# A change to a kernel

A Trainium2 kernel in raw Bass. Each change is traced through the code before it is run; then its result is given, and at the end why.

## The inputs

From the reference program:

~~~python
kernel_name = 'mk_vit_tower_cls_d2_tok_img768_r4_ea8677'
~~~

The reference program's inputs, by name, type and shape:

~~~text
x: float32 [32, 3, 96, 96]
cls_tok: float32 [1, 1, 192]
L0_tok_W: float32 [768, 192]
L0_tok_b: float32 [192]
L0_tok_positions: float32 [1, 192, 14, 14]
L0_tok_cls_embedding: float32 [1, 1, 192]
L0_attn_A_w1: float32 [192, 384]
L0_attn_A_b1: float32 [384]
L0_attn_A_w2: float32 [384, 16]
L0_attn_A_b2: float32 [16]
L0_attn_B_w1: float32 [192, 384]
L0_attn_B_b1: float32 [384]
L0_attn_B_w2: float32 [384, 16]
L0_attn_B_b2: float32 [16]
L0_attn_C_w1: float32 [192, 384]
L0_attn_C_b1: float32 [384]
L0_attn_C_w2: float32 [384, 16]
L0_attn_C_b2: float32 [16]
L0_attn_d_w1: float32 [192, 192]
L0_attn_d_b1: float32 [192]
L0_attn_d_w2: float32 [192, 192]
L0_attn_d_b2: float32 [192]
L0_attn_D_param: float32 [192]
L0_attn_log_dt: float32 [192]
L0_ffn_Wr: float32 [8, 192]
L0_ffn_Wi: float32 [8, 768, 192]
L0_ffn_bi: float32 [8, 768]
L0_ffn_Wo: float32 [8, 192, 768]
L0_ffn_bo: float32 [8, 192]
L1_attn_down_W: float32 [192, 96]
L1_attn_down_b: float32 [96]
L1_attn_up_W: float32 [96, 192]
L1_attn_up_b: float32 [192]
L1_attn_f_in_W: float32 [96, 384]
L1_attn_f_conv_w: float32 [192, 4]
L1_attn_f_conv_b: float32 [192]
L1_attn_f_xproj_W: float32 [192, 56]
L1_attn_f_dt_W: float32 [24, 192]
L1_attn_f_dt_b: float32 [192]
L1_attn_f_A_log: float32 [192, 16]
L1_attn_f_D: float32 [192]
L1_attn_f_out_W: float32 [192, 96]
L1_attn_f_ln_g: float32 [96]
L1_attn_f_ln_b: float32 [96]
L1_attn_b_in_W: float32 [96, 384]
L1_attn_b_conv_w: float32 [192, 4]
L1_attn_b_conv_b: float32 [192]
L1_attn_b_xproj_W: float32 [192, 56]
L1_attn_b_dt_W: float32 [24, 192]
L1_attn_b_dt_b: float32 [192]
L1_attn_b_A_log: float32 [192, 16]
L1_attn_b_D: float32 [192]
L1_attn_b_out_W: float32 [192, 96]
L1_attn_b_ln_g: float32 [96]
L1_attn_b_ln_b: float32 [96]
L1_ffn_router_w: float32 [8, 192]
L1_ffn_router_b: float32 [8]
L1_ffn_expert_w: float32 [8, 192, 192]
L1_ffn_expert_b: float32 [8, 192]
~~~

## The kernel

This version passes the check below. Parts that the changes do not touch are left out, as marked.

~~~python
import numpy as np
import concourse.bass as bass
from concourse import mybir
from contextlib import ExitStack
BATCH, SEQ, D = 32, 38, 192
GROUPS = 4
IMG = BATCH // GROUPS
T = IMG * SEQ
HALF = T // 2
GRID = 6
NP = GRID * GRID
KP, PDIM = 6, 128
DM, DR = 128, 64
PK = T + HALF
NSEQ = PK // SEQ
NS = 16
FB = 128 // NS
QB = 2
MAIN_BLOCKS, FEAT_BLOCKS = DM // FB, D // FB
# ... lines 20 to 25 stand in the diff
BN, RANK = 96, 24
TILES, TW = 3, 102
STARTS = (0, 101, 202)
EPS = 1e-5
A_MIN, A_MAX = 1e-13, 3e22
RESTART = 1e16
PAIRS = GROUPS * TILES * TW * 2
CAP_BLOCKS = -(-GROUPS * TILES * TW // 128)
BLOCKS = (PAIRS + EXPERTS * 127) // 128
assert BLOCKS % 3 == 0
SCATTERS = 16 * (2 * TILES + 1)
M_CHAIN = 17
NBLK = 128
def _layout(widths):
    at, out = 0, {}
    for name, width in widths:
        out[name] = (at, width)
        at += width
# ... lines 44 to 50 stand in the diff
]
W128 = [
    ("ident", 128), ("gsum", 128 + MAIN_BLOCKS - 1), ("gsumr", 128 + DR + REST_BLOCKS - 1), ("d_w2", PAD), ("rank", EXPERTS),
    ("r_w", EXPERTS), ("eoff", EXPERTS), ("blk", CAP_BLOCKS), ("below", EXPERTS * EXPERTS), ("bid", BLOCKS), ("tri", TW),
    ("down", BN), ("down_b", 1), ("up", D), ("up_b", 2),
]
for _d in "fb":
    W128 += [(_d + "in_x", PAD), (_d + "in_z", PAD), (_d + "taps", 4 * PAD), (_d + "cb", 2), (_d + "xdt", RANK), (_d + "xb", NBLK), (_d + "xc", NBLK),
             (_d + "xdt_r", RANK), (_d + "xb_r", NBLK), (_d + "xc_r", NBLK), (_d + "dtw", PAD), (_d + "dtb", 2),
             (_d + "Dp", 2), (_d + "out", BN), (_d + "out_r", BN), (_d + "lng", 2)]
W128 += [("er_w", EXPERTS), ("er_b", 1), ("eb", D), ("ew", EXPERTS * D), ("ewp", EXPERTS // 2 * D), ("end", DR)]
ATA, C128A = _layout(W128A)
AT, C128 = _layout(W128)
W64A = [("m1_w", 1344), ("blank", DR)]
# ... lines 65 to 70 left out
    def __init__(self, sem, per_group, start=0):
        self.sem, self.per_group, self.start = sem, per_group, start
    def after(self, g, k):
        return g * self.per_group + (self.start + k)
# ... lines 75 to 78 left out
def vit_tower(nc, x_p, c128a, c64a, c128, c64, ex_m, ex_r, ex_b, out_m, out_r):
    fp32, bf16, i32, u32 = mybir.dt.float32, mybir.dt.bfloat16, mybir.dt.int32, mybir.dt.uint32
    ALU, ACT, AX = mybir.AluOpType, mybir.ActivationFunctionType, mybir.AxisListType
    with ExitStack() as ctx:
        def sb(name, shape, dt=fp32):
            return ctx.enter_context(nc.sbuf_tensor(name, shape, dt))
        def sem(name):
            return ctx.enter_context(nc.semaphore(name))
        def sig(name, per_group):
            return Signal(sem(name), per_group)
        CM = sb("CM", [128, C128])
        CR = sb("CR", [128, C64])
        ones_d = sb("ones_d", [128, 128])
        ones_bn = sb("ones_bn", [BN, BN])
        eps_col = sb("eps_col", [128, 1])
        posb_m = sb("posb_m", [128, NP])
        posb_r = sb("posb_r", [DR, NP])
# ... lines 96 to 98 left out
        WX = sb("WX", [128, 3, FFN + FT * D + FT])
        WXR = sb("WXR", [128, 3, FFN])
        WXB = sb("WXB", [128, 3, D])
        CMA = WX[:, :, :].rearrange("p b n -> p (b n)")[:, 0:C128A]
        CRA = WX[:, :, :].rearrange("p b n -> p (b n)")[:, C128A:C128A + C64A]
        assert C128A + C64A <= 3 * (FFN + FT * D + FT)
        def cm(name, a=0, b=None, p=128, p0=0):
            buf, (at, width) = (CMA, ATA[name]) if name in ATA else (CM, AT[name])
            return buf[p0:p, at + a:at + (width if b is None else b)]
# ... lines 108 to 110 left out
        def halves(name, of=None):
# ... lines 112 to 114 left out
        P, M, Q = Stage(), Stage(), Stage()
# ... lines 116 to 135 left out
        def scan_buffers(s, name):
            s.V = sb(name + "_V", [NBLK, T])
            s.R = sb(name + "_R", [NBLK, T])
            s.DL = sb(name + "_DL", [128, PK])
            s.UP = sb(name + "_UP", [128, PK])
            s.OM = sb(name + "_OM", [128, PK])
            s.WV = sb(name + "_WV", [128, PK])
            s.TM = sb(name + "_TM", [128, PK])
# ... lines 144 to 147 left out
        M.Cm, M.Cr, M.VE, M.RS, M.SQm, M.SQr, M.SQrK = Q.Cm, Q.Cr, Q.VE, Q.RS, Q.SQm, Q.SQr, Q.SQrK
        gate_buffers(M, "m")
        gate_buffers(Q, "q")
        M.ACCK = sb("m_ACC", [128, TILES * D + DR])
        M.ACC = M.ACCK[:, 0:TILES * D].rearrange("p (t n) -> p t n", t=TILES)
# ... lines 153 to 155 left out
        xp = sb("xp", [128, KP, IMG * NP])
# ... lines 157 to 162 left out
        ZS = sb("ZS", [128, PK])
# ... lines 164 to 166 left out
        dAK, BBK = (sb(x, [128, SLOTS * QB * T]) for x in ("dA", "BB"))
        aP = sb("aP", [128, 2, 2, PK])
# ... lines 169 to 179 left out
        dAq, BBq = (x[:, :].rearrange("p (a b t) -> p a b t", a=SLOTS, b=QB) for x in (dAK, BBK))
# ... lines 181 to 191 left out
        ZERO = WXR[:, :, :].rearrange("p b n -> p (b n)")[:, 0:CAP_BLOCKS * EXPERTS * D // 8]
# ... lines 193 to 196 left out
        for s, src, z, ur, gr in ((FW, Q, ZS[:, :], P.Xr, HIDr),
                                  (BW, P, aP[:, 1, 0, :], P.Xm[0:DR, :], HID[0:DR, 2, :])):
            s.DL, s.UP, s.OM, s.WV, s.TM = src.DL, src.UP, src.OM, src.WV, src.TM
# ... lines 200 to 206 left out
        HBm, HBr = HID[:, 0, :], HID[0:DR, 1, :]
        PS = ctx.enter_context(nc.psum_tensor("PS", [128, 8, 512], fp32))
        Y_BANK = (3, 0)
        MEAN_BANK, ROUTE_BANK = 4, 7
        HIDDEN_ORDER = (9, 10, 0, 1, 2, 3, 4, 5, 6, 7, 8)
        HIDDEN_BANKS = (5, 6)
        X_BANK, Z_BANK, L_BANK, Q_BANK, QR_BANK = 6, 5, 5, 7, 4
        AFTER_BANK, BW_BANK = Y_BANK, (1, 2)
        slots_d = nc.dram_tensor("slots_d", [EXPERTS * CAP_BLOCKS * 128, D], fp32, kind="Internal").ap()
        outs_d = nc.dram_tensor("outs_d", [BLOCKS * 128, D], fp32, kind="Internal").ap()
        gates_d = nc.dram_tensor("gates_d", [EXPERTS, T], fp32, kind="Internal").ap()
        rows_d = nc.dram_tensor("rows_d", [2, 2, D, T], fp32, kind="Internal").ap()
        h_md = nc.dram_tensor("h_md", [GROUPS, DM, T], fp32, kind="Internal").ap()
# ... lines 220 to 226 stand in the diff
        s_block = [sem(f"s_block{i}") for i in range(3)]
        s_wide = [sem(f"s_wide{i}") for i in range(3)]
        s_narrow = [sem(f"s_narrow{i}") for i in range(3)]
        out_rows = [sem(f"out_rows{i}") for i in range(3)]
        h_loaded, keep_loaded, gathered = sig("h_loaded", 32), sig("keep_loaded", 16), sig("gathered", 16 * 2 * TILES)
        stored, out_free = sig("stored", 32), sig("out_free", 1)
        negA_bounded, prep_pool, prep_act = sem("negA_bounded"), sem("prep_pool"), sem("prep_act")
        blank = sem("blank")
        BLANKS = 18
        def norm_signals(s, n, count):
            s.ln_mean, s.ln_var = sig(n + "_ln_mean", count), sig(n + "_ln_var", count)
            s.ln_centred, s.ln_squares = sig(n + "_ln_centred", 2 * count), sig(n + "_ln_squares", 2 * count)
            s.ln_log, s.ln_rstd, s.ln_x = sig(n + "_ln_log", count), sig(n + "_ln_rstd", count), sig(n + "_ln_x", count)
        def gate_signals(s, n):
            s.logits_mm, s.logits_ready, s.logits_T = sig(n + "_logits_mm", 1), sig(n + "_logits_ready", 1), sig(n + "_logits_T", 1)
            s.gap_ready, s.ratio_ready = sig(n + "_gap_ready", 1), sig(n + "_ratio_ready", 1)
        norm_signals(P, "p", 1)
        norm_signals(M, "m", 1)
        for s, was in ((L, M), (Q, P)):
            s.ln_mean, s.ln_var, s.ln_centred, s.ln_squares = (later(x) for x in (was.ln_mean, was.ln_var, was.ln_centred, was.ln_squares))
            s.ln_log, s.ln_rstd, s.ln_x = later(was.ln_log), later(was.ln_rstd), later(was.ln_x)
        gate_signals(M, "m")
# ... lines 249 to 255 stand in the diff
        P.rows_written, rows_written = both_passes("rows_written", 96)
        P.landed, landed = zip(*(both_passes(f"landed{i}", 32 * QSTEPS // SLOTS) for i in range(SLOTS)))
        (P.b_times_w, b_times_w), (P.decay_ready, decay_ready) = (both_passes(x, QSTEPS) for x in ("b_times_w", "decay_ready"))
        P.scanned, q_scanned = both_passes("q_scanned", QSTEPS)
        P.product, q_product = both_passes("q_product", QSTEPS)
# ... lines 261 to 267 stand in the diff
        xtok_mm, xtok_copied = sig("xtok_mm", 2), sig("xtok_copied", 2)
        scan_out = sig("scan_out", 1)
        pair_ready, ranks_mm, slots_ready = sig("pair_ready", 1), sig("ranks_mm", 1), sig("slots_ready", 1)
        table, table_ready = sem("table"), sem("table_ready")
        t_mm, xt_copied, wide_mm, gelu_ready = sig("t_mm", 1), sig("xt_copied", 1), sig("wide_mm", 2), sig("gelu_ready", 2)
        narrow_mm, y_copied = sig("narrow_mm", 1), sig("y_copied", 1)
        rows_ready, rows_chain, mixed = sig("rows_ready", 1), sig("rows_chain", 3), sig("mixed", TILES)
        final = Signal(sem("final"), 1, start=1)
        tok_mm = sig("tok_mm", 2)
        hid_mm, hid_ready = sig("hid_mm", 11), sig("hid_ready", 11)
        a_mm, b1_mm, c1_mm = sig("a_mm", 1), sig("b1_mm", 1), sig("c1_mm", 1)
        a_ready, b1_ready, c1_ready = sig("a_ready", 1), sig("b1_ready", 1), sig("c1_ready", 1)
        delta_mm, delta_ready, packed_x = sig("delta_mm", 1), sig("delta_ready", 1), sig("packed_x", 1)
        ap_ready, b_times_a = sig("ap_ready", QSTEPS), sig("b_times_a", QSTEPS)
# ... lines 282 to 295 left out
        def seqs(ap):
            return ap.rearrange("p (s t) -> p s t", t=SEQ)
        PARTS = [(slice(0, 128), slice(0, T), slice(0, T), slice(0, DM)),
                 (slice(0, DR), slice(T, PK), slice(0, HALF), slice(DM, D)),
                 (slice(DR, 128), slice(T, PK), slice(HALF, T), slice(DM, D))]
        MAIN_REST = (slice(0, T), slice(T, PK))
# ... lines 302 to 329 left out
        def landings(k, c):
            return k * (QSTEPS // SLOTS) + c // SLOTS + 1
        def follower(i, p):
            return (i, p + 1) if p < 2 else (i + 1, 0)
        def previous(i, p):
            return (i, p - 1) if p else (i - 1, 2)
        def is_end(b):
            return isinstance(b, int) and b == BLOCKS - 1
        def early(b, n):
            return isinstance(b, int) and b < n
        def is_first(g):
            return isinstance(g, int) and g == 0
        def is_last(g):
            return isinstance(g, int) and g == GROUPS - 1
# ... lines 344 to 350 stand in the diff
                sp.dma_start(CM[:, a:b], c128[:, a:b]).then_inc(s_const[i], 16)
                a, b = SEG64[i], SEG64[i + 1]
# ... lines 353 to 360 stand in the diff
                    sp.dma_start(rows_d[p % 2, kind, 0:DM, :], x[:, 0:T]).then_inc(P.rows_written.sem, 16)
                    sp.dma_start(rows_d[p % 2, kind, DM:D, 0:HALF], x[0:DR, T:PK]).then_inc(P.rows_written.sem, 16)
                    sp.dma_start(rows_d[p % 2, kind, DM:D, HALF:T], x[DR:128, T:PK]).then_inc(P.rows_written.sem, 16)
            def fill_slot(k, c, slot, signal):
                for kind, ring in enumerate((dAq, BBq)):
                    rows, per, j = rows_d[k, kind, 0:DM, :], MAIN_BLOCKS, c * QB
                    if j >= MAIN_BLOCKS:
                        rows, per, j = rows_d[k, kind, DM:D, :], REST_BLOCKS, j - MAIN_BLOCKS
                    rows = rows.rearrange("(i j) t -> i j t", j=per)[:, j:j + QB, :].rearrange("i j t -> i (j t)")
                    sp.dma_start(ring[:, slot].rearrange("p b t -> p (b t)"),
                                 rows.unsqueeze(0).broadcast_to([NS, FB, QB * T])).then_inc(signal.sem, 16)
            def read_first_rows(s, c):
                if s or c >= SLOTS:
                    sp.wait_ge(P.scanned.sem, P.scanned.after(s, c - SLOTS + 1))
                fill_slot(s % 2, c, c % SLOTS, P.landed[c % SLOTS])
            def first(s, p, m):
                if s is not None:
                    sp.wait_ge(P.rows_written.sem, P.rows_written.after(s, 96))
                for c in range(QSTEPS):
                    if c == 5:
                        if m is not None:
                            sp.wait_ge(scan_out.sem, scan_out.after(m, 1))
                            sp.dma_start(h_md[m], M.Hm[:, :]).then_inc(h_stored.sem, 16)
                            sp.dma_start(h_rd[m], M.Hr[:, :]).then_inc(h_stored.sem, 16)
                        if follows(p) is not None:
                            sp.wait_ge(tok_mm.sem, tok_mm.after(p, 2))
                            sp.dma_start(xp[:, :, :], x_p[p + 1]).then_inc(s_x, 16)
                    if c == QSTEPS - 1 and p is not None:
# ... lines 389 to 394 stand in the diff
                return sp.value_load(tab_expert[0:1, bass.ds(b, 1)], min_val=0, max_val=EXPERTS - 1)
            def load_wide(expert, p):
                sp.dma_start(WX[:, p, 0:WI], ex_m[bass.ds(expert, 1), :, 0:WI].rearrange("e p n -> p (e n)")).then_inc(s_wide[p], 16)
                sp.dma_start(WXR[DR:128, p, :], ex_r[bass.ds(expert, 1), :, :].rearrange("e p n -> p (e n)")).then_inc(s_wide[p], 16)
            def load_narrow(expert, p):
                sp.dma_start(WX[:, p, WI:], ex_m[bass.ds(expert, 1), :, WI:].rearrange("e p n -> p (e n)")).then_inc(s_narrow[p], 16)
                sp.dma_start(WXB[:, p, :], ex_b[bass.ds(expert, 1), :, :].rearrange("e p n -> p (e n)").broadcast_to([128, D])).then_inc(s_narrow[p], 16)
            def place_of(b):
                return sp.value_load(tab_rows[0:1, bass.ds(b, 1)], min_val=0, max_val=EXPERTS * CAP_BLOCKS - 1)
            def load_rows(place, p):
                sp.dma_start(XB[:, p, :], slots_d.rearrange("(a r) n -> a r n", r=128)[bass.ds(place, 1), :, :].rearrange("a r n -> r (a n)")).then_inc(s_block[p], 16)
            def load_block(i, p):
                b = 3 * i + p
                place, expert = place_of(b), expert_of(b)
# ... lines 409 to 417 left out
            sp.wait_ge(s_zero, 128)
# ... lines 419 to 448 left out
            def write_rows(g, k):
                sp.wait_ge(Q.w_ready.sem, Q.w_ready.after(g, k + 1))
                for kind, x in enumerate((DIRS[k].DL, DIRS[k].WV)):
                    sp.dma_start(rows_d[k, kind, 0:DM, :], x[:, 0:T]).then_inc(rows_written.sem, 16)
                    sp.dma_start(rows_d[k, kind, DM:D, 0:HALF], x[0:DR, T:PK]).then_inc(rows_written.sem, 16)
                    sp.dma_start(rows_d[k, kind, DM:D, HALF:T], x[DR:128, T:PK]).then_inc(rows_written.sem, 16)
            def rows_there(g, k):
                sp.wait_ge(rows_written.sem, rows_written.after(g, 96 * (k + 1)))
            def read_rows(g, k, c):
                n, slot = k * QSTEPS + c, c % SLOTS
                if n >= SLOTS or not is_first(g):
                    sp.wait_ge(q_scanned.sem, q_scanned.after(g, n - SLOTS + 1))
# ... lines 461 to 502 left out
        def _(pool):
            pool.sem_inc(out_free.sem, 1)
            nc.gpsimd.memset(ones_d[:, :], 1.0 / D)
# ... lines 506 to 511 left out
            def decay_step(s, c):
                slot = c % SLOTS
# ... lines 514 to 528 left out
            def first(s, p, m):
                for c in range(QSTEPS):
# ... lines 531 to 538 left out
                    if m is not None and c == 9:
                        pool.wait_ge(s_zero, 128)
# ... lines 541 to 598 left out
        def _(act):
            act.wait_ge(s_const[0], 64)
# ... lines 601 to 605 left out
            nc.scalar.activation(posb_m[:, :], cm("posm"), ACT.Identity, bias=cm("tok_b", 0, 1))
            nc.scalar.activation(posb_r[:, :], cm("posr", p=DR), ACT.Identity, bias=cm("tok_b", 1, 2, p=DR)).then_inc(prep_act, 1)
# ... lines 608 to 615 left out
            def log_of(s, rows, bank, log):
                nc.scalar.activation(s.VE[0:rows, :], PS[0:rows, bank, 0:T], ACT.Ln, bias=eps_col[0:rows, :]).then_inc(log.sem, 1)
# ... lines 618 to 620 left out
            def both_rstd(p, m):
                parts = [(s, g, bank) for s, g, bank in ((M, m, ROUTE_BANK), (P, p, MEAN_BANK)) if g is not None]
                for s, g, bank in parts:
                    act.wait_ge(s.ln_var.sem, s.ln_var.after(g, 1))
                    nc.scalar.activation(s.VE[:, :], PS[:, bank, 0:T], ACT.Ln, bias=eps_col[:, :]).then_inc(s.ln_log.sem, 1)
# ... lines 626 to 636 left out
            def logits(s, g, bank, bias):
                act.wait_ge(s.logits_mm.sem, s.logits_mm.after(g, 1))
                kw = {} if bias is None else {"bias": bias}
# ... lines 640 to 643 left out
            def hidden(g, first, last):
                for i in range(first, last):
# ... lines 646 to 648 left out
                    nc.scalar.activation(dst, PS[0:rows, HIDDEN_BANKS[i % 2], 0:T], ACT.Silu,
                                         bias=cm("m1_b", j, j + 1, p=rows)).then_inc(hid_ready.sem, 1)
            def inputs(g, k):
                d, s = "fb"[k], DIRS[k]
                act.wait_ge(in_mm.sem, in_mm.after(g, 2 * k + 1))
                nc.scalar.activation(s.ZS, PS[:, Z_BANK, 0:PK], ACT.Silu)
                act.wait_ge(in_mm.sem, in_mm.after(g, 2 * k + 2))
                for h, cols in enumerate(MAIN_REST):
                    nc.scalar.activation(s.UP[:, cols], PS[:, X_BANK, cols], ACT.Silu, bias=cm(d + "cb", h, h + 1))
                nc.scalar.activation(s.URr[:, 0:HALF], PS[0:DR, X_BANK, T:PK], ACT.Silu, bias=cm(d + "cb", 1, 2, p=DR))
                nc.scalar.activation(s.URr[:, HALF:T], PS[DR:128, X_BANK, T:PK], ACT.Silu, bias=cm(d + "cb", 1, 2, p0=DR)).then_inc(u_ready.sem, 1)
# ... lines 660 to 662 left out
            def raw_steps(g, k):
# ... lines 664 to 667 left out
                for h, cols in enumerate(MAIN_REST):
                    nc.scalar.activation(DIRS[k].DL[:, cols], PS[:, Z_BANK, cols], ACT.Identity, bias=cm(d + "dtb", h, h + 1))
                    last = nc.scalar.activation(DIRS[k].TM[:, cols], PS[:, Z_BANK, cols], ACT.Abs, bias=cm(d + "dtb", h, h + 1))
                last.then_inc(dt_raw.sem, 1)
            def step_logs(g, k, out):
# ... lines 673 to 679 left out
                if g is not None:
                    act.wait_ge(exp_dt.sem, exp_dt.after(g, k + 1))
                    if k or not is_first(g):
                        act.wait_ge(Q.w_ready.sem, Q.w_ready.after(g, k))
                    nc.scalar.activation(LZ, s.OM[:, :], ACT.Ln, bias=1.0).then_inc(log_dt_ready.sem, 1)
                if out is not None:
                    power_of(Q, BN, bn_log, bn_rstd, *out)
            def q_decay(g, k, c):
                slot = c % SLOTS
# ... lines 689 to 699 left out
                    q_decay(g + 1, 0, c - QSTEPS)
            def p_decay(g, c):
                if c == 0:
                    act.wait_ge(a_ready.sem, a_ready.after(g, 1))
                if g or c >= EXPS:
                    act.wait_ge(b_times_a.sem, b_times_a.after(g, c - EXPS + 1))
                    act.wait_ge(ap_ready.sem, ap_ready.after(g, c - EXPS + 1))
                for i in range(QB):
                    j = c * QB + i
                    last = nc.scalar.activation(EXq[:, c % EXPS, i, :], AS[g % 2][:, :], ACT.Exp, scale=neg_dtq[:, j:j + 1])
                last.then_inc(P.decay_ready.sem, 1)
            def output(g, k):
                act.wait_ge(out_mm.sem, out_mm.after(g, k + 1))
                nc.scalar.activation(DIRS[k].YT, PS[0:BN, AFTER_BANK[k], 0:T], ACT.Copy).then_inc(out_copied.sem, 1)
# ... lines 714 to 719 stand in the diff
                        p_decay(s, n + AHEAD)
                    elif p is not None and n + AHEAD >= QSTEPS:
                        p_decay(p, n + AHEAD - QSTEPS)
                    if n == 2:
                        if p is not None:
                            squares(P, p, 0)
                        if m is not None:
                            squares(M, m, 0)
                    if n == 3:
                        both_rstd(p, m)
                    if n == 4:
                        if m is not None:
                            logits(M, m, ROUTE_BANK, None)
                        if p is not None:
                            hidden(p, 0, 4)
                    if n == 5 and p is not None:
                        act.wait_ge(P.ln_x.sem, P.ln_x.after(p, 1))
                        if s is not None:
                            act.wait_ge(P.w_ready.sem, P.w_ready.after(s, 1))
# ... lines 739 to 752 stand in the diff
                        if p is not None:
                            act.wait_ge(a_mm.sem, a_mm.after(p, 1))
                            nc.scalar.activation(AS[p % 2][:, :], PS[:, HIDDEN_BANKS[1], 0:T], ACT.Abs, bias=cm("m2_b", 0, 1)).then_inc(a_ready.sem, 1)
                            act.wait_ge(b1_mm.sem, b1_mm.after(p, 1))
                            nc.scalar.activation(PS[:, BW_BANK[p % 2], 0:T], PS[:, BW_BANK[p % 2], 0:T], ACT.Identity, bias=cm("m2_b", 1, 2)).then_inc(b1_ready.sem, 1)
                            act.wait_ge(c1_mm.sem, c1_mm.after(p, 1))
                            nc.scalar.activation(CS[p % 2][:, :], PS[:, HIDDEN_BANKS[0], 0:T], ACT.Identity, bias=cm("m2_b", 2, 3)).then_inc(c1_ready.sem, 1)
                    if n == 8 and m is not None:
                        act.wait_ge(xtok_mm.sem, xtok_mm.after(m, 1))
                        act.wait_ge(scatter_free.sem, scatter_free.after(m, 1))
                        nc.scalar.activation(XTOK[0:TW, 0:2, :], PS[0:TW, MEAN_BANK, 0:2 * D].rearrange("p (t n) -> p t n", n=D), ACT.Copy).then_inc(xtok_copied.sem, 1)
                        act.wait_ge(xtok_mm.sem, xtok_mm.after(m, 2))
                        nc.scalar.activation(XTOK[0:TW, 2, :], PS[0:TW, MEAN_BANK, 0:D], ACT.Copy).then_inc(xtok_copied.sem, 1)
            first_pass(act, first)
            def gelus(i, p):
# ... lines 768 to 770 left out
                for h in range(2):
                    act.wait_ge(wide_mm.sem, wide_mm.after(b, h + 1))
                    for j in range(HALF_FT):
                        f = h * HALF_FT + j
                        last = nc.scalar.activation(HX[:, p, f, :], PS[:, WIDE_BANK + 2 * p + h, j * 128:(j + 1) * 128], ACT.Gelu,
                                                    bias=WX[:, p, FFN + f:FFN + f + 1])
# ... lines 777 to 805 left out
            def part_b(g, tail, nxt):
                for n in range(QSTEPS):
# ... lines 808 to 820 left out
                    if nxt is not None:
                        if n == 3:
                            act.wait_ge(bott_mm.sem, bott_mm.after(nxt, 1))
                            nc.scalar.activation(hb(0), seqs(PS[0:BN, L_BANK, 0:T]), ACT.Identity, bias=cm("down_b", p=BN)).then_inc(bott_ready.sem, 1)
# ... lines 825 to 842 left out
            act.wait_ge(s_const[2], 32)
            second_pass(act, part_a, part_b)
        @block.vector
        def _(dve):
            for part in (CRA[DR:128, :], CR[DR:128, :], P.HrK[DR:128, :], P.XrK[DR:128, :], P.SQrK[DR:128, :], HIDrK[DR:128, :],
# ... lines 848 to 850 left out
                nc.vector.memset(part, 0.0).then_inc(blank, 1)
            dve.wait_ge(blank, BLANKS)
            dve.wait_ge(s_const[0], 64)
# ... lines 854 to 858 left out
            def link(s, g, ins):
                links[s] += 1
                ins.then_inc(s.chain.sem, 1)
                dve.wait_ge(s.chain.sem, s.chain.after(g, links[s]))
# ... lines 863 to 877 left out
            def gates_top(s, g, bank):
# ... lines 879 to 881 left out
                link(s, g, nc.vector.tensor_copy(L, PS[0:TW, bank, 0:TILES * EXPERTS].rearrange("p (t e) -> p t e", e=EXPERTS)))
                def pick(src, m, oh):
                    link(s, g, nc.vector.tensor_reduce(m, src, AX.X, ALU.max))
                    link(s, g, nc.vector.tensor_tensor(q, src, over(m), ALU.is_equal))
                    link(s, g, nc.vector.tensor_tensor(q, q, rank, ALU.mult))
                    link(s, g, nc.vector.tensor_reduce(rk, q, AX.X, ALU.max))
                    link(s, g, nc.vector.tensor_tensor(oh, q, over(rk), ALU.is_equal))
                pick(L, m1, oh1)
                link(s, g, nc.vector.scalar_tensor_tensor(L2, oh1, -3.0e38, L, ALU.mult, ALU.add))
# ... lines 891 to 896 left out
            def gates_weights(s, g):
                (L, q, oh1, oh2, L2, w), (m1, m2, gap, ratio, den, inv, w2, rk) = gate_views(s)
                dve.wait_ge(s.ratio_ready.sem, s.ratio_ready.after(g, 1))
                link(s, g, nc.vector.tensor_scalar(den, ratio, 1.0, None, ALU.add))
                dve.wait_ge(shift_exp.sem, shift_exp.after(g, 1))
                link(s, g, nc.vector.tensor_reduce(rk, s.gate[0:TW, 7], AX.X, ALU.add))
                link(s, g, nc.vector.scalar_tensor_tensor(den, rk, 1e-9, den, ALU.mult, ALU.add))
                link(s, g, nc.vector.reciprocal(inv, den))
                link(s, g, nc.vector.tensor_tensor(w2, ratio, inv, ALU.mult))
                link(s, g, nc.vector.tensor_tensor(oh1, oh1, over(inv), ALU.mult))
                link(s, g, nc.vector.tensor_tensor(oh2, oh2, over(w2), ALU.mult))
                nc.vector.tensor_tensor(w, oh1, oh2, ALU.add).then_inc(s.gates_ready.sem, 1)
            def route(g):
# ... lines 910 to 912 left out
                link(M, g, nc.vector.tensor_scalar(den, ratio, 1.0, None, ALU.add))
                link(M, g, nc.vector.reciprocal(kw1, den))
                nc.vector.tensor_tensor(kw2, ratio, kw1, ALU.mult)
            def give_slots(g):
                (L, q, oh1, oh2, pos, pair), _ = gate_views(M)
                slot1, slot2 = (KEEP[:, :, 2 * EXPERTS + j] for j in (2, 3))
                dve.wait_ge(ranks_mm.sem, ranks_mm.after(g, 1))
                link(M, g, nc.vector.tensor_tensor(pos, PS[0:TW, ROUTE_BANK, 0:TILES * EXPERTS].rearrange("p (t e) -> p t e", e=EXPERTS),
# ... lines 921 to 923 left out
                link(M, g, nc.vector.tensor_tensor(L, oh2, pos, ALU.mult))
                nc.vector.tensor_reduce(slot1, q, AX.X, ALU.add)
                link(M, g, nc.vector.tensor_reduce(slot2, L, AX.X, ALU.add))
# ... lines 927 to 933 left out
            def first_b_product(g, c):
                slot = c % SLOTS
# ... lines 936 to 940 left out
            def first_step(g, c):
                slot = c % SLOTS
# ... lines 943 to 955 left out
            def b_product(g, k, c):
                slot = c % SLOTS
# ... lines 958 to 962 left out
            def direction_step(g, k, c):
                n, slot, back = k * QSTEPS + c, c % SLOTS, k == 1
# ... lines 965 to 974 left out
            def tokens(g):
                for k in range(2):
                    Hs, rows, pos, cls, bank = ((P.Hm, 128, posb_m, "cls_m", HIDDEN_BANKS[0]), (P.Hr, DR, posb_r, "cls_r", HIDDEN_BANKS[1]))[k]
                    hv = seqs(Hs[:, :])
                    nc.vector.tensor_copy(hv[:, :, 0:2], cm(cls, p=rows).unsqueeze(1).broadcast_to([rows, IMG, 2]))
                    dve.wait_ge(tok_mm.sem, tok_mm.after(g, k + 1))
                    last = nc.vector.tensor_tensor(hv[:, :, 2:SEQ],
                                                   PS[0:rows, bank, 0:IMG * NP].rearrange("p (b t) -> p b t", t=NP),
                                                   pos[:, :].unsqueeze(1).broadcast_to([rows, IMG, NP]), ALU.add)
                last.then_inc(P.residual.sem, 1)
                dve.wait_ge(P.residual.sem, P.residual.after(g, 1))
            def first_scan_input(g):
                dve.wait_ge(delta_ready.sem, delta_ready.after(g, 1))
                dve.wait_ge(packed_x.sem, packed_x.after(g, 1))
# ... lines 989 to 1003 stand in the diff
                    last = nc.vector.tensor_tensor(h[:, toks], BASE[g % 2][rows, cols], PS[rows, Y_BANK[g % 2], cols], ALU.add)
                last.then_inc(scan_out.sem, 1)
                dve.wait_ge(scan_out.sem, scan_out.after(g, 1))
            def steps(g, k):
                s = DIRS[k]
                links[PREP] = 5 * k
                dve.wait_ge(dt_raw.sem, dt_raw.after(g, k + 1))
                dve.wait_ge(exp_dt.sem, exp_dt.after(g, k + 1))
                link(PREP, g, nc.vector.tensor_scalar(s.TM[:, :], s.OM[:, :], 1.0, -1.0, ALU.add, ALU.add))
                dve.wait_ge(log_dt_ready.sem, log_dt_ready.after(g, k + 1))
                link(PREP, g, nc.vector.tensor_tensor(s.OM[:, :], s.OM[:, :], s.TM[:, :], ALU.subtract))
                link(PREP, g, nc.vector.tensor_tensor(s.OM[:, :], s.OM[:, :], LZ, ALU.add))
                link(PREP, g, nc.vector.scalar_tensor_tensor(s.DL[:, :], s.DL[:, :], 0.0, s.OM[:, :], ALU.max, ALU.add))
                link(PREP, g, nc.vector.tensor_tensor(s.WV[:, :], s.DL[:, :], s.UP[:, :], ALU.mult))
                assert links[PREP] == 5 * k + 5, links[PREP]
                first = slice(SEQ - 1, SEQ) if k == 1 else slice(0, 1)
                nc.vector.memset(seqs(s.DL[:, :])[:, :, first], RESTART).then_inc(Q.w_ready.sem, 1)
            def gated_output(g, k):
                d, s = "fb"[k], DIRS[k]
                dve.wait_ge(q_summed.sem, q_summed.after(g, (k + 1) * QSTEPS))
                for h, cols in enumerate(MAIN_REST):
                    last = nc.vector.scalar_tensor_tensor(s.TM[:, cols], s.UP[:, cols], cm(d + "Dp", h, h + 1), PS[:, Y_BANK[k], cols], ALU.mult, ALU.add)
# ... lines 1026 to 1028 left out
                nc.vector.tensor_tensor(s.GRr[:, 0:HALF], s.TM[0:DR, T:PK], s.ZS[0:DR, T:PK], ALU.mult)
                nc.vector.tensor_tensor(s.GRr[:, HALF:T], s.TM[DR:128, T:PK], s.ZS[DR:128, T:PK], ALU.mult).then_inc(y_gated.sem, 1)
# ... lines 1031 to 1034 left out
            def output_norm(g, k):
# ... lines 1036 to 1038 left out
                link(NORM, g, nc.vector.tensor_tensor(Q.Cm[0:BN, :], Q.Cm[0:BN, :], Q.RS[0:BN, :], ALU.mult))
                nc.vector.tensor_scalar(YS[:, k, :], Q.Cm[0:BN, :], cm(d + "lng", 0, 1, p=BN), cm(d + "lng", 1, 2, p=BN),
                                        ALU.mult, ALU.add).then_inc(bn_done.sem, 1)
            def first(s, p, m):
                links[M], links[P] = 0, 0
                for n in range(QSTEPS):
# ... lines 1045 to 1051 left out
                    if n == 1:
                        if p is not None:
                            centre(P, P, p, 0, MEAN_BANK)
# ... lines 1055 to 1064 left out
                    if n == 7:
                        if p is not None:
                            first_scan_input(p)
                            assert links[P] == P.chain.per_group, links[P]
                        if m is not None:
                            route(m)
                    if n == 8 and m is not None:
                        give_slots(m)
                        assert links[M] == M.chain.per_group, ("M", links[M])
            dve.wait_ge(prep_act, 3)
            dve.wait_ge(s_const[1], 32)
# ... lines 1076 to 1083 left out
            used, blocks, start, delta, end, last_b = (counts[:, j, :] for j in range(6))
# ... lines 1085 to 1093 left out
            nc.vector.scalar_tensor_tensor(delta, start, 128.0, cm("eoff", p=TW), ALU.mult, ALU.subtract)
# ... lines 1095 to 1125 left out
            dve.wait_ge(s_const[2], 32)
# ... lines 1127 to 1138 left out
            def find_rows(g):
                rows_links[0] = 0
                (L, q, oh1, oh2, L2, w), _ = gate_views(M)
                dve.wait_ge(keep_loaded.sem, keep_loaded.after(g, 16))
                db = delta.unsqueeze(1).broadcast_to([TW, TILES, EXPERTS])
# ... lines 1144 to 1206 left out
            def part_b(g, tail, nxt):
                for n in range(QSTEPS):
# ... lines 1209 to 1218 left out
                    if tail is not None:
# ... lines 1220 to 1224 left out
                        if n == 5:
                            gates_weights(Q, tail)
                            assert links[Q] == Q.chain.per_group, ("Q", links[Q])
                        if n == 6:
                            gates_rows(Q, tail, Q_BANK)
                    if n == 7:
                        if nxt is not None:
                            if g is not None:
                                dve.wait_ge(out_mm.sem, out_mm.after(g, 1))
                            steps(nxt, 0)
                        if g is not None:
                            output_norm(g, 0)
            second_pass(dve, part_a, part_b)
# ... lines 1238 to 1244 stand in the diff
                mm(out, wm, s.Xm[:, :], True, False)
                return mm(out, wr, s.XrK[:, :], False, True)
            def mean(s, src, g, li, bank):
                mm(PS[:, bank, 0:T], ones_d[:, :], src.Hm[:, :], True, False)
                mm(PS[:, bank, 0:T], ones_d[:, :], src.HrK[:, :], False, True).then_inc(s.ln_mean.sem, 1)
            def variance(s, g, li, bank):
                pe.wait_ge(s.ln_squares.sem, s.ln_squares.after(g, 2 * li + 2))
                mm(PS[:, bank, 0:T], ones_d[:, :], s.SQm, True, False)
                mm(PS[:, bank, 0:T], ones_d[:, :], s.SQrK[:, :], False, True).then_inc(s.ln_var.sem, 1)
            def hidden(g, first, last):
                for i in range(first, last):
                    a = HIDDEN_ORDER[i] * 128
                    if i >= 2:
                        pe.wait_ge(hid_ready.sem, hid_ready.after(g, i - 1))
# ... lines 1259 to 1285 left out
            def project_z(k):
                main, lower, upper = (w[0:BN, :] for w in halves("fb"[k] + "in_z"))
                out, x = PS[:, Z_BANK, :], hb(0)
                mm(seqs(out[:, 0:T]), main, x, True, True)
                mm(seqs(out[:, T:PK]), lower, x[:, 0:IMG // 2, :], True, False)
                return mm(seqs(out[:, T:PK]), upper, x[:, IMG // 2:, :], False, True)
            def project_taps(k):
# ... lines 1293 to 1295 left out
                for s in range(4):
                    w, x = tap(s)
                    mm(seqs(out[:, 0:T]), w[:, 0:128], x, s == 0, s == 3)
                for s in range(4):
                    w, x = tap(s)
                    mm(seqs(out[:, T:PK]), w[:, 192:320], x[:, 0:IMG // 2, :], s == 0, False)
                    last = mm(seqs(out[:, T:PK]), w[:, 128:256], x[:, IMG // 2:, :], False, s == 3)
                return last
            def packed(out, name, x, p=128):
                main, lower, upper = (w[0:p, :] for w in halves(name))
                mm(out[:, 0:T], main, x[:, 0:T], True, True)
                mm(out[:, T:PK], lower, x[:, 0:HALF], True, False)
                return mm(out[:, T:PK], upper, x[:, HALF:T], False, True)
# ... lines 1309 to 1336 left out
            def add_states(bank, c):
                for i in range(QB):
# ... lines 1339 to 1342 left out
                    else:
                        at = FEAT_BLOCKS - 1 - j
                        mm(PS[:, bank, T:PK], cm("gsumr", DR + at, DR + at + 128), x[:, 0:HALF], j == MAIN_BLOCKS, False)
                        last = mm(PS[:, bank, T:PK], cm("gsumr", at, at + 128), x[:, HALF:T], False, j == FEAT_BLOCKS - 1)
                return last
            def first_sum(g, c):
# ... lines 1349 to 1351 left out
                add_states(Y_BANK[g % 2], c).then_inc(P.summed.sem, 1)
            def sum_step(g, k, c):
# ... lines 1354 to 1357 left out
                add_states(Y_BANK[k], c).then_inc(q_summed.sem, 1)
            def token_rows(g, tiles):
                for t in tiles:
                    a, col = STARTS[t], t % 2 * D
                    mm(PS[0:TW, MEAN_BANK, col:col + DM], M.Xm[:, a:a + TW], cm("ident"), True, True)
                    last = mm(PS[0:TW, MEAN_BANK, col + DM:col + D], M.XrK[:, a:a + TW], cm("ident", 0, DR), True, True)
                last.then_inc(xtok_mm.sem, 1)
            def ranks(g):
                pe.wait_ge(pair_ready.sem, pair_ready.after(g, 1))
                tri = cm("tri", p=TW)
                for t in range(TILES + 1):
                    out = PS[0:TW, ROUTE_BANK, t * EXPERTS:(t + 1) * EXPERTS]
                    for u in range(min(t + 1, TILES)):
                        last = mm(out, tri if u == t else ones_tw[:, :], M.gate[0:TW, 5, u, :], u == 0, u == min(t, TILES - 1))
                last.then_inc(ranks_mm.sem, 1)
            def patch_products(g, k):
                lo = (0, DM)[k]
                for j in range(KP):
# ... lines 1376 to 1382 stand in the diff
                patch_products(p, 0)
                patch_products(p, 1)
# ... lines 1385 to 1390 stand in the diff
                    if n == 1:
                        if p is not None:
                            pe.wait_ge(P.residual.sem, P.residual.after(p, 1))
                            mean(P, P, p, 0, MEAN_BANK)
                        if m is not None:
                            pe.wait_ge(scan_out.sem, scan_out.after(m, 1))
                            mean(M, M, m, 0, ROUTE_BANK)
                    if n == 4:
                        if m is not None:
                            pe.wait_ge(s_const[1], 32)
                            pe.wait_ge(s_const[2], 32)
                            logits(M, m, ROUTE_BANK, cm("r_w", 0, 128), cr("r_w", 0, 128))
                        if p is not None:
                            pe.wait_ge(P.ln_x.sem, P.ln_x.after(p, 1))
                            hidden(p, 0, 4)
                    if n == 5:
                        if p is not None:
                            pe.wait_ge(hid_ready.sem, hid_ready.after(p, 2))
                            (mw, ml, mu), (rw, rl, ru) = halves("d_w2"), halves("d_w2", cr)
                            out = PS[:, MEAN_BANK, :]
                            mm(out[:, 0:T], mw, HID[:, 9, :], True, False)
                            mm(out[:, 0:T], rw, HIDrK[:, :], False, True)
                            mm(out[:, T:PK], ml, HID[:, 9, 0:HALF], True, False)
                            mm(out[:, T:PK], rl, HIDrK[:, 0:HALF], False, False)
                            mm(out[:, T:PK], mu, HID[:, 9, HALF:T], False, False)
                            mm(out[:, T:PK], ru, HIDrK[:, HALF:T], False, True).then_inc(delta_mm.sem, 1)
# ... lines 1417 to 1421 left out
                    if n == 7:
# ... lines 1423 to 1429 left out
                        if m is not None:
                            ranks(m)
                            if p is not None:
                                pe.wait_ge(delta_ready.sem, delta_ready.after(p, 1))
# ... lines 1434 to 1441 left out
                    if n == 2:
                        if p is not None:
                            variance(P, p, 0, MEAN_BANK)
# ... lines 1445 to 1592 left out
def _main_zero(v):
    v = np.asarray(v)
    out = np.zeros((128, 2, v.shape[1]), np.float32)
# ... lines 1596 to 1600 left out
def _arrays(inp):
    I = {k: np.asarray(v) for k, v in inp.items()}
    x = I["x"].reshape(GROUPS, IMG, 3, GRID, 16, GRID, 16).transpose(0, 2, 4, 6, 1, 3, 5)
    x_p = np.ascontiguousarray(x.reshape(GROUPS, KP, 128, IMG * NP).transpose(0, 2, 1, 3))
    c128, c64 = np.zeros((128, C128), np.float32), np.zeros((DR, C64), np.float32)
    c128a, c64a = np.zeros((128, C128A), np.float32), np.zeros((DR, C64A), np.float32)
    def put(name, a):
        a = _rows(a)
        buf, (at, width) = (c128a, ATA[name]) if name in ATA else (c128, AT[name])
# ... lines 1610 to 1616 left out
    def with_blanks(w):
        w = _rows(w)
        none = np.zeros((w.shape[0], DR), np.float32)
        return np.concatenate([w[:, 0:DM], none, w[:, DM:D], none], axis=1)
    put("tok_W", I["L0_tok_W"].reshape(KP, 128, D).transpose(1, 0, 2))
    near = np.arange(GRID) * 14 // GRID
    pos = I["L0_tok_positions"][0][:, near][:, :, near].reshape(D, NP)
    put("posm", pos[0:DM])
    put("posr", pos[DM:D])
    put("tok_b", _main_rest(I["L0_tok_b"]))
    cls = np.stack([I["cls_tok"][0, 0], I["L0_tok_cls_embedding"][0, 0]], axis=1)
    put("cls_m", cls[0:DM])
    put("cls_r", cls[DM:D])
    put("ident", np.eye(128, dtype=np.float32))
    for name, per, lead in (("gsum", MAIN_BLOCKS, 0), ("gsumr", REST_BLOCKS, DR)):
        ones = np.zeros((NS, FB, 128 + lead + per - 1), np.float32)
# ... lines 1633 to 1640 left out
    b1 = np.concatenate([b1, np.zeros(64, np.float32)]).reshape(11, 128).T
# ... lines 1642 to 1646 left out
    put("d_b2", _main_rest(I[a + "d_b2"]))
# ... lines 1648 to 1668 left out
    for d in "fb":
        p = b + d + "_"
# ... lines 1671 to 1695 left out
    return {"x_p": x_p, "c128a": c128a, "c64a": c64a, "c128": c128, "c64": c64, "ex_m": ex_m, "ex_r": ex_r, "ex_b": ex_b}
# ... lines 1697 to 1708 left out
~~~

## The check

Each version is built for the chip and then run in the instruction-level simulator with its race detector on. The run must end, and the outputs must be finite and agree with the reference within bounds. A version can fail by a data race, a semaphore race, a deadlock, NaN or inf, wrong values, a read of memory that it has not written, or a refusal by the build. The simulator fills memory that was never written with NaN and refuses most reads of bytes that still belong to an earlier tile. The race detector takes semaphore waits and drains, with what follows from them, as order. Queue order serves between TensorE's matmuls and transposes, except in the row-tile case below; on another engine it does not order a compute instruction's write after an earlier compute instruction's read, whatever the distance. It also counts as data races, when nothing orders them, two engines on one PSUM bank and 32-partition quadrant, reads included; two matmuls from different row tiles of one tiling mode into one bank and quadrant; and two Pool instructions in which different Q7 cores both read or both write the same 16 partitions, the cores being counted from each operand's start partition. A wait on an engine's compute instruction covers its earlier compute instructions. Most reads of SBUF or PSUM bytes last written under another tensor's name are refused, padding included.

## Change 1, to the kernel above

~~~diff
--- before.py
+++ after.py
@@ -20,6 +20,7 @@
 REST_BLOCKS = FEAT_BLOCKS - MAIN_BLOCKS
 QSTEPS = FEAT_BLOCKS // QB
 SLOTS, AHEAD, EXPS = 4, 2, 3
+WARM = 24
 MIX_PARTS, MIX_FROM = 6, QSTEPS - 2
 EXPERTS, FFN = 8, 768
 FT = FFN // 128
@@ -44,7 +45,7 @@
     return out, at
 PAD = DM + DR + 2 * DR
 W128A = [
-    ("tok_W", KP * D), ("posm", NP), ("posr", NP), ("tok_b", 2), ("cls_m", 2), ("cls_r", 2),
+    ("tok_W", KP * D), ("tok_blank", DR), ("posm", NP), ("posr", NP), ("tok_b", 2), ("cls_m", 2), ("cls_r", 2),
     ("log_dt", 2), ("log_dtq", FEAT_BLOCKS), ("fAlog", FEAT_BLOCKS), ("bAlog", FEAT_BLOCKS),
     ("m1_w", 1344), ("m1_b", 11), ("m2_w", 9 * NBLK), ("m2_b", 3),
     ("d_b2", 2), ("D0", 2),
@@ -220,7 +221,7 @@
         h_rd = nc.dram_tensor("h_rd", [GROUPS, DR, T], fp32, kind="Internal").ap()
         keep_d = nc.dram_tensor("keep_d", [GROUPS, TW, TILES * (2 * EXPERTS + 4)], fp32, kind="Internal").ap()
         s_const = [sem(f"s_const{i}") for i in range(3)]
-        s_x = sem("s_x")
+        s_x, s_tok = sem("s_x"), sem("s_tok")
         turn_taken = sem("turn_taken")
         s_zero = sem("s_zero")
         h_stored, scattered, scatter_free = sig("h_stored", 32), sig("scattered", SCATTERS), sig("scatter_free", 1)
@@ -249,7 +250,7 @@
         gate_signals(Q, "q")
         M.acc_started, M.back_T = sig("m_acc_started", 1), sig("m_back_T", 1)
         Q.gates_ready, Q.gates_T, Q.gates_T_ready = (sig("q_" + x, 1) for x in ("gates_ready", "gates_T", "gates_T_ready"))
-        P.w_ready, Q.w_ready = sig("p_w_ready", 1), sig("q_w_ready", 2)
+        P.w_ready, Q.w_ready, base_ready = sig("p_w_ready", 1), sig("q_w_ready", 2), sig("base_ready", 1)
         def both_passes(name, count):
             one = sig(name, count)
             return one, Signal(one.sem, 2 * count, GROUPS * count)
@@ -261,7 +262,7 @@
         P.summed, q_summed = both_passes("q_summed", QSTEPS)
         b_mm, c_mm, c_copied, y_taken = sig("b_mm", 2), sig("c_mm", 2), sig("c_copied", 2), sig("y_taken", 2)
         P.residual, M.residual, Q.residual = sig("p_residual", 1), sig("m_residual", 1), sig("q_residual", 1)
-        P.chain, M.chain, Q.chain = sig("p_chain", 2), sig("m_chain", M_CHAIN), sig("q_chain", 19)
+        P.chain, M.chain, Q.chain = sig("p_chain", 1), sig("m_chain", M_CHAIN), sig("q_chain", 19)
         PREP.chain, NORM.chain = sig("prep_chain", 10), sig("norm_chain", 2)
         P.work = P
         hb_copied = sig("hb_copied", 1)
@@ -344,7 +345,8 @@
         @block.sync
         def _(sp):
             sp.dma_start(xp[:, :, :], x_p[0, :, :, :]).then_inc(s_x, 16)
-            sp.dma_start(CMA, c128a[:, :]).then_inc(s_const[0], 16)
+            sp.dma_start(CMA[:, 0:KP * D + DR], c128a[:, 0:KP * D + DR]).then_inc(s_tok, 16)
+            sp.dma_start(CMA[:, KP * D + DR:], c128a[:, KP * D + DR:]).then_inc(s_const[0], 16)
             sp.dma_start(CRA[0:DR, :], c64a[:, :]).then_inc(s_const[0], 16)
             for i in range(3):
                 a, b = SEG128[i], SEG128[i + 1]
@@ -353,8 +355,6 @@
                 sp.dma_start(CR[0:DR, a:b], c64[:, a:b]).then_inc(s_const[i], 16)
             sp.wait_ge(prep_pool, 2)
             zeros = slots_d.rearrange("(p j r) n -> p j (r n)", p=128, j=8)
-            for j in range(8):
-                sp.dma_start(zeros[:, j, :], ZERO).then_inc(s_zero, 16)
             def write_first_rows(p):
                 sp.wait_ge(P.w_ready.sem, P.w_ready.after(p, 1))
                 for kind, x in enumerate((P.DL, P.WV)):
@@ -389,6 +389,8 @@
                         write_first_rows(p)
                     if s is not None:
                         read_first_rows(s, c)
+                    if s == 0 and c >= SLOTS:
+                        sp.dma_start(zeros[:, c - SLOTS, :], ZERO).then_inc(s_zero, 16)
             first_pass(sp, first)
             WI = FFN + FT
             def expert_of(b):
@@ -714,6 +716,12 @@
             def output_squares(g, k):
                 act.wait_ge(bn_centred.sem, bn_centred.after(g, k + 1))
                 nc.scalar.activation(Q.SQm[0:BN, :], Q.Cm[0:BN, :], ACT.Square).then_inc(bn_squares.sem, 1)
+            def delta(s, p):
+                act.wait_ge(delta_mm.sem, delta_mm.after(p, 1))
+                if s is not None:
+                    act.wait_ge(P.rows_written.sem, P.rows_written.after(s, 96))
+                nc.scalar.activation(P.DL[:, 0:T], PS[:, MEAN_BANK, 0:T], ACT.Sigmoid, bias=cm("d_b2", 0, 1))
+                nc.scalar.activation(P.DL[:, T:PK], PS[:, MEAN_BANK, T:PK], ACT.Sigmoid, bias=cm("d_b2", 1, 2)).then_inc(delta_ready.sem, 1)
             def first(s, p, m):
                 for n in range(QSTEPS):
                     if s is not None and n + AHEAD < QSTEPS:
@@ -739,14 +747,13 @@
                         nc.scalar.activation(P.UP[:, 0:T], P.Xm[:, :], ACT.Copy)
                         nc.scalar.activation(P.UP[0:DR, T:PK], P.Xr[:, 0:HALF], ACT.Copy)
                         nc.scalar.activation(P.UP[DR:128, T:PK], P.Xr[:, HALF:T], ACT.Copy).then_inc(packed_x.sem, 1)
+                        if s is None:
+                            delta(s, p)
                         hidden(p, 4, 8)
                     if n == 6 and p is not None:
                         hidden(p, 8, 11)
-                        act.wait_ge(delta_mm.sem, delta_mm.after(p, 1))
                         if s is not None:
-                            act.wait_ge(P.rows_written.sem, P.rows_written.after(s, 96))
-                        nc.scalar.activation(P.DL[:, 0:T], PS[:, MEAN_BANK, 0:T], ACT.Sigmoid, bias=cm("d_b2", 0, 1))
-                        nc.scalar.activation(P.DL[:, T:PK], PS[:, MEAN_BANK, T:PK], ACT.Sigmoid, bias=cm("d_b2", 1, 2)).then_inc(delta_ready.sem, 1)
+                            delta(s, p)
                     if n == 7:
                         if m is not None:
                             ratio(M, m)
@@ -989,15 +996,16 @@
                 link(P, g, nc.vector.tensor_scalar(P.OM[:, :], P.DL[:, :], -1.0, 1.0, ALU.mult, ALU.add))
                 for h, cols in enumerate(MAIN_REST):
                     nc.vector.scalar_tensor_tensor(P.WV[:, cols], P.OM[:, cols], dt0[:, h:h + 1], P.UP[:, cols], ALU.mult, ALU.mult)
-                link(P, g, nc.vector.memset(seqs(P.DL[:, :])[:, :, 0:1], 0.0))
+                nc.vector.memset(seqs(P.DL[:, :])[:, :, 0:1], 0.0).then_inc(P.w_ready.sem, 1)
                 for rows, cols, toks, feats in PARTS:
                     x, h, D0 = (P.Xm, P.Hm, cm("D0", 0, 1)) if feats.start == 0 else (P.Xr, P.Hr, cm("D0", 1, 2, p=DR))
                     last = nc.vector.scalar_tensor_tensor(BASE[g % 2][rows, cols], x[:, toks], D0, h[:, toks], ALU.mult, ALU.add)
-                last.then_inc(P.w_ready.sem, 1)
+                last.then_inc(base_ready.sem, 1)
             def first_scan_output(g, before):
                 if before >= 0:
                     dve.wait_ge(h_stored.sem, h_stored.after(before, 32))
                     dve.wait_ge(M.ln_centred.sem, M.ln_centred.after(before, 2))
+                dve.wait_ge(base_ready.sem, base_ready.after(g, 1))
                 dve.wait_ge(P.summed.sem, P.summed.after(g, QSTEPS))
                 for rows, cols, toks, feats in PARTS:
                     h = M.Hm if feats.start == 0 else M.Hr
@@ -1238,7 +1246,8 @@
         @block.tensor
         def _(pe):
             pe.wait_ge(prep_pool, 1)
-            pe.wait_ge(blank, BLANKS)
+            for _ in range(WARM):
+                nc.tensor.matmul(PS[:, Y_BANK[1], 0:128], ones_d[:, :], ones_d[:, :], start=True, stop=True)
             def mm(out, lhsT, rhs, first, last):
                 return nc.tensor.matmul(out, lhsT, rhs, start=first, stop=last)
             def both(out, s, wm, wr):
@@ -1376,7 +1385,7 @@
                     last = mm(PS[:, HIDDEN_BANKS[k], 0:IMG * NP], cm("tok_W", j * D + lo, j * D + lo + 128), xp[:, j, :], j == 0, j == KP - 1)
                 last.then_inc(tok_mm.sem, 1)
             def patches(p):
-                pe.wait_ge(s_const[0], 64)
+                pe.wait_ge(s_tok, 16)
                 pe.wait_ge(s_x, 16 * p + 16)
                 if p:
                     pe.wait_ge(c1_ready.sem, c1_ready.after(p - 1, 1))
@@ -1385,6 +1394,8 @@
             def first(s, p, m):
                 if p == 0:
                     patches(0)
+                    pe.wait_ge(blank, BLANKS)
+                    pe.wait_ge(s_const[0], 64)
                 for n in range(QSTEPS):
                     if n == 0 and m is not None:
                         first_sum(m, QSTEPS - 1)
~~~

### Trace

1. The hunks, in order.
 - `WARM = 24` is a new constant.
 - `("tok_blank", DR)` puts 64 columns after `tok_W` in `W128A`.
 - `s_tok` is a new semaphore.
 - `base_ready` is a new signal, one per group.
 - `P.chain` goes from 2 per group to 1.
 - The one `CMA` load becomes two, columns 0:1216 on `s_tok` and the rest on `s_const[0]`.
 - The eight zeroing DMAs of `slots_d` leave the prologue and go into the SP's `first`, for `s == 0` and `c >= SLOTS`.
 - ACT's sigmoid becomes `delta(s, p)`, called at n = 5 if `s` is None and otherwise at n = 6.
 - In DVE's `first_scan_input` the memset of `P.DL` raises `w_ready`, and the BASE ops raise `base_ready`. `first_scan_output` waits `base_ready`.
 - PE drops its first `blank` wait and runs 24 matmuls of `ones_d` into bank 0. `patches` waits `s_tok`, and `blank` and `s_const[0]` are waited after `patches(0)`.

2. Layout. FB = 8, so MAIN_BLOCKS = 16, FEAT_BLOCKS = 24, QSTEPS = 12. C128A = 1152 + 64 + 72 + 6 + 2 + 72 + 1344 + 11 + 1152 + 3 + 4 = 3882, and C64A = 1408. The sum of 5290 stays below 3 × 1926 = 5778, so the assert holds. The view lies inside `WX`, so nothing grows.

3. Are all columns that `patches` reads inside the `s_tok` load? The last stationary slice is j = 5, lo = 128: `cm("tok_W", 1088, 1216)`. The load is `CMA[:, 0:KP * D + DR]`, that is 0:1216, all 128 partitions. The last 64 columns are `tok_blank`, which stays at the `np.zeros` of `c128a`. They feed output rows 64..127 of the rest bank, and `tokens` reads only `PS[0:rows...]` with rows = DR there. The values are finite and unused.

4. Does `s_const[0]` still reach 64? It takes the second part of CMA, CRA, the first CM segment and the first CR segment: 4 × 16 = 64. ACT, DVE and (after `patches(0)`) PE wait for it in full. `posm`, `tok_b` and `m1_w` all lie past column 1216 and so under that count. `s_tok` has one DMA and one threshold, 16, so no partial count can satisfy it.

5. Warm matmuls. PE waits `prep_pool` 1. Pool's first memset is `ones_d`, ahead of the first increment unless it carries that increment itself, and a wait on a compute instruction covers its engine's earlier compute instructions. The operands are fp32 [128, 128] and the output is 128 fp32 columns of one bank, with start and stop set. Does another engine touch bank 0 then? Printed users are `Y_BANK[1]`, for the sums of groups 1 and 3 and the second pass. ACT's early banks are 5, 6, 4, 7 and 1 or 2. Some of the `blank` memset parts are not printed; the printed ones are SBUF pads. Later sums in bank 0 come from the same PE queue and restart it with `first_mm`, which per the Trainium skill's PSUM page clears the written bits and overwrites.

6. The moved `blank` wait. Before it, PE now reads `ones_d`, `tok_W` and `xp` only; none is a printed blank part. `mean`, the first reader of `HrK`, comes at n = 1, after the wait. `tokens(0)` still waits `tok_mm` and reads `posb` after `prep_act` 3.

7. Zero DMAs. c = 4..11 is eight trips, with `zeros[:, 0..7]`, so 8 × 16 = 128. Could Pool's `pool.wait_ge(s_zero, 128)` under `m is not None`, c = 9, wait on something not issued? The m work follows the scan by a round: PE does `first_sum(m, QSTEPS - 1)` at n = 0, the leftover step of the previous round's `s`. So `s == 0` precedes `m == 0`, and SP has issued all eight before reaching the m = 0 round. The round with s = 0 needs no scatter from Pool. Thus no cycle appears. `sp.wait_ge(prep_pool, 2)` stays ahead, so ZERO is filled. The SP's own `s_zero` 128 wait after the first pass still stands.

8. Early `delta` for p = 0. It waits `delta_mm`; PE raises that at n = 5 after `hid_ready.after(p, 2)`, and ACT produced those in `hidden(p, 0, 4)` at n = 4. PE's delta products stand at the head of its n = 5 block and do not need ACT's hidden 4..7. No deadlock. With `s` None nothing earlier holds `P.DL`. For p ≥ 1 order and waits are unchanged. `d_b2` lies under `s_const[0]`.

9. `w_ready` on the memset. The link on OM (chain value g + 1) completes OM's read of `P.DL` before the memset writes it. The two WV ops precede the memset on DVE, so SP's wait covers WV as well as DL. `links[P]` is now 1, equal to `per_group` 1. ACT's overwrite of `P.UP` needs only the WV reads, and those are covered.

10. What did the old `w_ready` cover that it no longer does? The BASE ops' reads of `P.Xm`, `P.Xr`, `P.Hm`, `P.Hr`, and the writes of BASE. The RAW on BASE closes with `dve.wait_ge(base_ready.sem, base_ready.after(g, 1))`.
 The WAR is subtler: `tokens(g + 1)` writes `P.Hm` on DVE, starting with the class copy that has no wait before it, and DVE queue order does not order a write after an earlier read. Through `w_ready`, rows and `landed`, DVE now learns only of the memset.
 However, the next round's B products are DVE instructions later than BASE, and their count `b_times_w` is needed by the scan on the same engine. A wait on it covers BASE too. The order of `tokens` against the first scan step lies in left-out lines 1045 to 1051, so this cannot be closed from print. The overwrite of `P.Xm` comes later in the round, after scan steps whose signals likewise cover BASE.

11. BASE itself: `BASE[g % 2]` is rewritten two groups on, after `first_scan_output` has waited `scan_out`. `P.OM` and `P.WV` of the next group follow `delta_ready`, hence `rows_written`, hence `w_ready`.

12. Weighing. No printed line fails. The riskiest place is the write of `P.Hm` by `tokens(g + 1)` after the earlier-signalled `first_scan_input`, where a data race would surface if `tokens` preceded every DVE self-wait. The riskiest new read, the `tok_W` tail before `s_const[0]`, is closed by `pe.wait_ge(s_tok, 16)` and the 1216-column load. The forecast is a pass, with a data race as the alternative.

Verdict before the run: it passes the check (chance of passing: 79 in 100).

### Result

The version passed the check. It also gave the right result on a Trainium2 chip.

## Why change 1 passed

A near version failed with a data race:

~~~text
RaceCondition: Single-core race (core 0)
READ(WX) without proper synchronization with prior op WRITE(WX) that updates s_const0 to 16, but this READ only waited on s_const0 >= 0. The prior op is SDMA packets on HWDGE queue of SP (qSPDynamicHW) engines 0,1,2,3,4,5,6,7,8,9,10,11,12,13,14,15 (#2 on engine 0).
Prior Instruction I-54 :  SP DMACopy out=[dt.float32@WX_set+1152:[[5778, 128], [1, 2666]]] in=[dt.float32@c128a_set+1152:[[3818, 128], [1, 2666]]] queue=qSPDynamicHW mode=Copy oob_is_err=True cce_op=AluOpType.bypass single_packet=False ant_dge_precooked=True  update:S[s_const0]+=16
[cut]
~~~

From that version to this one:

~~~diff
--- before.py
+++ after.py
@@ -46,5 +46,5 @@
 PAD = DM + DR + 2 * DR
 W128A = [
-    ("tok_W", KP * D), ("posm", NP), ("posr", NP), ("tok_b", 2), ("cls_m", 2), ("cls_r", 2),
+    ("tok_W", KP * D), ("tok_blank", DR), ("posm", NP), ("posr", NP), ("tok_b", 2), ("cls_m", 2), ("cls_r", 2),
     ("log_dt", 2), ("log_dtq", FEAT_BLOCKS), ("fAlog", FEAT_BLOCKS), ("bAlog", FEAT_BLOCKS),
     ("m1_w", 1344), ("m1_b", 11), ("m2_w", 9 * NBLK), ("m2_b", 3),
@@ -346,6 +346,6 @@
         def _(sp):
             sp.dma_start(xp[:, :, :], x_p[0, :, :, :]).then_inc(s_x, 16)
-            sp.dma_start(CMA[:, 0:KP * D], c128a[:, 0:KP * D]).then_inc(s_tok, 16)
-            sp.dma_start(CMA[:, KP * D:], c128a[:, KP * D:]).then_inc(s_const[0], 16)
+            sp.dma_start(CMA[:, 0:KP * D + DR], c128a[:, 0:KP * D + DR]).then_inc(s_tok, 16)
+            sp.dma_start(CMA[:, KP * D + DR:], c128a[:, KP * D + DR:]).then_inc(s_const[0], 16)
             sp.dma_start(CRA[0:DR, :], c64a[:, :]).then_inc(s_const[0], 16)
             for i in range(3):
~~~

The place most easily broken is PE's read of `tok_W` before `s_const[0]`. `patches(0)` now waits only `s_tok` and `s_x`. Its stationary slice is always 128 columns wide, `cm("tok_W", j * D + lo, j * D + lo + 128)`, and for j = 5, `lo` = 128 it covers columns 1088:1216, though `tok_W` ends at 1152.

`("tok_blank", DR)` gives those last 64 columns to a pad, and the first load, `CMA[:, 0:KP * D + DR]`, ends at 1216. `pe.wait_ge(s_tok, 16)` therefore covers every column read. The 64 extra products reach only output rows that `tokens` does not read, since it takes `PS[0:rows...]` with `rows` = DR.

The near version had no pad and cut the load at `KP * D` = 1152. Columns 1152:1216 came from the second DMA. The message names it: I-54 writes WX from 1152 for 2666 columns (3818 − 1152) and raises `s_const0`, while a READ of WX waited on `s_const0` >= 0. The reading instruction is cut; it is likely PE's matmul. The rule is the message's: a read needs order after the DMA that wrote those bytes, here by a wait on that DMA's semaphore. The DMA page of the Trainium skill agrees, since the full increment of 16 is what shows landed data.

The trace in hindsight. The forecast was right. Step 3 decided it: the last slice is 1088:1216 and the `s_tok` load ends at 1216. The widths recount to 3882 + 1408 = 5290, below 5778. Step 3's "stays at the `np.zeros`" rests on the printed `put` calls; some are left out. Step 5 rests on left-out lines for which instruction raises `prep_pool`, and step 7 on the left-out `first_pass`. Step 10 left open whether `tokens(g + 1)` can write `P.Hm` before the BASE reads end; the deciding lines are not printed, and its remark on `b_times_w` is a guess. The pass settles that for the checker in this build, without showing which line orders them.

To carry over. When one load is split over two semaphores so that a consumer can start early, compute the last column its widest slice reads, padding included, and check that the awaited load reaches it.
